# A change to a kernel

A Trainium2 kernel in raw Bass. Each change is traced through the code before it is run; then its result is given, and at the end why.

## The inputs

From the reference program:

~~~python
kernel_name = 'mk_prb_d1_jaxref_r4_a9d5df'
~~~

The reference program's inputs, by name, type and shape:

~~~text
L0_attn_x: float32 [8, 512, 256]
L0_attn_ln1_g: float32 [256]
L0_attn_ln1_b: float32 [256]
L0_attn_ln2_g: float32 [256]
L0_attn_ln2_b: float32 [256]
L0_attn_att_time_mix: float32 [1, 1, 256]
L0_attn_att_combined_mix: float32 [1, 1, 256]
L0_attn_time_decay: float32 [256]
L0_attn_time_first: float32 [256]
L0_attn_Wk: float32 [256, 256]
L0_attn_Wv: float32 [256, 256]
L0_attn_Wr: float32 [256, 256]
L0_attn_Wo: float32 [256, 256]
L0_attn_ffn_time_mix: float32 [1, 1, 256]
L0_attn_ffn_combined_mix: float32 [1, 1, 256]
L0_attn_Fk: float32 [1024, 256]
L0_attn_Fv: float32 [256, 1024]
L0_attn_Fr: float32 [256, 256]
L0_ffn_norm_weight: float32 [256]
L0_ffn_router_weight: float32 [16, 256]
L0_ffn_router_bias: float32 [16]
L0_ffn_fc1_weight: float32 [16, 1024, 256]
L0_ffn_fc1_bias: float32 [16, 1024]
L0_ffn_fc2_weight: float32 [16, 256, 1024]
L0_ffn_fc2_bias: float32 [16, 256]
~~~

## The kernel

This version passes the check below. Parts that the changes do not touch are left out, as marked.

~~~python
import numpy as np
import concourse.bass as bass
from concourse import mybir
from contextlib import ExitStack
F32, F32R, BF16, I32 = mybir.dt.float32, mybir.dt.float32r, mybir.dt.bfloat16, mybir.dt.int32
U32 = mybir.dt.uint32
ALU, ACT, AX = mybir.AluOpType, mybir.ActivationFunctionType, mybir.AxisListType
P = 128
NSEQ, T, C = 8, 512, 256
N = NSEQ * T
CC = C // P
TT = T // P
NT = N // P
H = 4 * C
HF = H // P
E, F, CAP = 16, 1024, N // 16
FF = F // P
HALVES = CAP // P
SEG = P // E
ROW = C + E
EPS = 1e-5
# ... lines 22 to 28 stand in the diff
TILE = PCOL + 1
DIAG = TILE + NT
NCONST = DIAG + 8
def build(nc, x, params, w_proj, w_fk, w_fv, router_w, router_b, fc1, fc1_b, fc2, fc2_b, const, bits_i, bits_f, out):
    rows = nc.dram_tensor("token_rows", (N, ROW), F32).ap()
    logit_rows = nc.dram_tensor("logit_rows", (NSEQ, E, T), F32).ap()
    index_rows = nc.dram_tensor("index_rows", (E, CAP), F32).ap()
    ctx = ExitStack()
    with ctx:
        def sb(name, shape, dt=F32):
            return ctx.enter_context(nc.sbuf_tensor(name, shape, dt))
        def sem(name):
            return ctx.enter_context(nc.semaphore(name))
        prm = sb("prm", [P, 11, CC])
        cst = sb("cst", [P, NCONST])
        bit_i = sb("bit_i", [P, 48], I32)
        bit_f = sb("bit_f", [P, 48])
# ... lines 46 to 51 stand in the diff
        rwn = sb("rwn", [P, CC, E])
        rb = sb("rb", [E, 1])
        gates = sb("gates", [P, NT * E])
        xsel = sb("xsel", [P, T])
        xs = sb("xs", [P, T])
        sgn = sb("sgn", [P, 8])
        cand = sb("cand", [P, 2], I32)
        rej = sb("rej", [P, 1], I32)
# ... lines 60 to 63 left out
        st2 = sb("st2", [P, TT, 6])
# ... lines 65 to 67 left out
        hr, h32 = ([sb(f"{n}{i}", [P, T]) for i in range(2)] for n in ("hr", "h"))
# ... lines 69 to 75 left out
        wproj_h, wproj_l = (round_take(5 * CC * C).rearrange("p (w c o) -> p w c o", w=5, c=CC) for _ in range(2))
        wfk_h, wfk_l = (round_take(CC * H).rearrange("p (c o) -> p c o", c=CC) for _ in range(2))
        wfv_h, wfv_l = (round_take(HF * C).rearrange("p (f o) -> p f o", f=HF) for _ in range(2))
        xm1_h, xm1_l, xm2_h, xm2_l, y_h, y_l = (round_take(CC * T).rearrange("p (c t) -> p c t", c=CC) for _ in range(6))
        h_h, h_l = ([round_take(T) for _ in range(3)] for _ in range(2))
# ... lines 81 to 86 left out
        zT_c = zT[:, :].rearrange("p (c n) -> p c n", c=CC)
# ... lines 88 to 94 left out
        x3p = take(CC * (T + 2)).rearrange("p (c t) -> p c t", c=CC)
        xres, obuf = (take(TT * C).rearrange("p (j c) -> p j c", j=TT) for _ in range(2))
        def chunks():
            return take(CC * T).rearrange("p (c t) -> p c t", c=CC)
        thf, x4T = chunks(), chunks()
        FFN_END = at[0]
        u, xm, ek, th, kv, num, den = (chunks() for _ in range(7))
        x1p = [take(CC * (T + 2)).rearrange("p (c t) -> p c t", c=CC) for _ in range(2)]
        x2T = kv
        ap = take(CC * (T + 1)).rearrange("p (c t) -> p c t", c=CC)
        bp = take(CC * (T + 1)).rearrange("p (c t) -> p c t", c=CC)
        z2 = x4T.rearrange("p c t -> p (c t)").rearrange("p (j c) -> p j c", j=TT)
# ... lines 107 to 117 left out
        lt, ex, pt, mt = (take(NT * E) for _ in range(4))
# ... lines 119 to 141 left out
        ps = [ctx.enter_context(nc.psum_tensor(f"pair{i}", [P, 2, T], F32)) for i in range(4)]
        K_, V_, R_, O_ = ps
        const_in, proj_in, fk_in, fv_in, router_in, b1_in = (sem(n) for n in (
            "const_in", "proj_in", "fk_in", "fv_in", "router_in", "b1_in"))
        x_in = [sem(f"x_in{g}") for g in range(4)]
        dve_done, act_done = sem("dve_done"), sem("act_done")
        zero_done, var_ready, rstd_ready, var2_ready, rstd2_ready = (sem(n) for n in (
            "zero_done", "var_ready", "rstd_ready", "var2_ready", "rstd2_ready"))
        arena_b, mixing_ready = sem("arena_b"), sem("mixing_ready")
        z_ready, zT_psum, zT_ready = sem("z_ready"), sem("zT_psum"), sem("zT_ready")
        lg_psum, lg_ready = sem("lg_psum"), sem("lg_ready")
        z_stored = [sem("z_stored0"), sem("z_stored1")]
        lg_stored = [sem("lg_stored0"), sem("lg_stored1")]
        xsel_in = sem("xsel_in")
        x1_ready, u1_ready, xm1_ready, u1_used = sem("x1_ready"), sem("u1_ready"), sem("xm1_ready"), sem("u1_used")
        k_done, r_done, v_done = sem("k_done"), sem("r_done"), sem("v_done")
        ek_ready, th_ready, v_used, th_used = sem("ek_ready"), sem("th_ready"), sem("v_used"), sem("th_used")
        y_ready, wo_done, x2_ready, x2tok = sem("y_ready"), sem("wo_done"), sem("x2_ready"), sem("x2tok")
        v2_ready, r2_ready, ln2_ready = sem("v2_ready"), sem("r2_ready"), sem("ln2_ready")
        z2_ready, z2T_done, u2_ready, xm2_ready = sem("z2_ready"), sem("z2T_done"), sem("u2_ready"), sem("xm2_ready")
        fr_done, thf_ready, fk_done, relu_done, hh_ready = (sem(n) for n in (
# ... lines 163 to 169 stand in the diff
        tok_psum, exp_ready, gates_ready, gates_stored = (sem(n) for n in (
            "tok_psum", "exp_ready", "gates_ready", "gates_stored"))
        sub_ready = sem("sub_ready")
        tail_cnt, tail_psum, onehots_ready, ids_psum = (sem(n) for n in (
            "tail_cnt", "tail_psum", "onehots_ready", "ids_psum"))
        ids_ready, ids_stored, idr_in, idT_psum, idx_ready = (sem(n) for n in (
            "ids_ready", "ids_stored", "idr_in", "idT_psum", "idx_ready"))
        w1_in, w2_in, b2_in = ([sem(f"{n}_in{i}") for i in range(2)] for n in ("w1", "w2", "b2"))
        idx_g_early, idx_g_ready, idx_s_ready = sem("idx_g_early"), sem("idx_g_ready"), sem("idx_s_ready")
        rows_in = [sem("rows_in0"), sem("rows_in1")]
        w1h_ready, w1l_ready, w2h_ready, w2l_ready = (sem(n) for n in ("w1h_ready", "w1l_ready", "w2h_ready", "w2l_ready"))
        xeT_psum, xeT_ready, xeh_ready, xel_ready = (sem(n) for n in ("xeT_psum", "xeT_ready", "xeh_ready", "xel_ready"))
        fc1_done, gelu_done, heh_ready, hel_ready, fc2_done, ye_ready, yg_ready = (sem(n) for n in (
            "fc1_done", "gelu_done", "heh_ready", "hel_ready", "fc2_done", "ye_ready", "yg_ready"))
        added = sem("added")
        def product3(o, wh, wl, xh, xl, start, stop):
            nc.tensor.matmul(o, wh, xh, start=start, stop=False)
            nc.tensor.matmul(o, wh, xl, start=False, stop=False)
            return nc.tensor.matmul(o, wl, xh, start=False, stop=stop)
        class Chain:
            def __init__(self, eng, s, per_round=()):
                self.eng, self.s, self.base, self.n = eng, s, 0, 0
                self.per_round = list(per_round)
            def step(self, ins):
                self.n += 1
                return ins.then_inc(self.s, 1)
            def join(self, behind=0):
                self.eng.wait_ge(self.s, self.base + (self.n - behind))
            def link(self, ins):
                self.step(ins)
                self.join()
                return ins
            def begin(self):
                self.start, self.base, self.n = self.base + self.n, 0, 0
                self.per, self.i = self.per_round.pop(0), 0
            def round(self, i):
                assert self.i == 0 or self.n == self.per, (self.n, self.per)
                self.base, self.n, self.i = self.start + i * self.per, 0, 1
            def end(self, rounds):
                assert self.n == self.per, (self.n, self.per)
                self.base, self.n = self.start + rounds * self.per, 0
        def after(eng, signal, value):
            if not (isinstance(value, int) and value <= 0):
                eng.wait_ge(signal, value)
        def tell(eng, ins, signal, value):
            ins.then_inc(signal, 1)
            eng.wait_ge(signal, value)
        def passes(eng, chain, body):
            chain.begin()
            with eng.Fori(0, (NSEQ - 2) // 2) as j:
                for k in range(2):
                    chain.round(2 * j + k)
                    body(1 + 2 * j + k, (1 + k) % 2)
            chain.round(NSEQ - 2)
            body(NSEQ - 1, (NSEQ - 1) % 2)
# ... lines 225 to 236 left out
        def last_of(i, n):
            return isinstance(i, int) and i == n - 1
# ... lines 239 to 246 left out
        def _(sp):
# ... lines 248 to 297 left out
            for k in range(2):
                sp.dma_start(b2[k], fc2_b[k:k + 1, :].to_broadcast([P, C])).then_inc(b2_in[k], 16)
            sp.wait_ge(out_ready, NSEQ)
            sp.dma_start(out_b[NSEQ - 1], obuf).then_inc(out_stored, 16)
            with sp.Fori(1, E // 2) as j:
                for k in range(2):
                    e = 2 * j + k
                    sp.wait_ge(w1l_ready, e - 1)
                    sp.dma_start(w1[k], fc1[bass.ds(e, 1), :, :, :].rearrange("e p c f -> (e p) c f")).then_inc(w1_in[k], 16)
                    sp.wait_ge(w2l_ready, e - 1)
                    sp.dma_start(w2[k], fc2[bass.ds(e, 1), :, :, :].rearrange("e p f d -> (e p) f d")).then_inc(w2_in[k], 16)
                    sp.wait_ge(ye_ready, e - 1)
                    sp.dma_start(b2[k], fc2_b[bass.ds(e, 1), :].to_broadcast([P, C])).then_inc(b2_in[k], 16)
        @block.gpsimd
        def _(pool):
            G = nc.gpsimd
            pool.wait_ge(zero_done, 1)
            pool.wait_ge(var_ready, 1)
# ... lines 316 to 333 stand in the diff
                early = isinstance(e, int) and e < 2
                after(pool, xel_ready, 0 if early else e - 1)
                G.tensor_copy(idx_g[:, k, :], idx[:, bass.ds(2 * e, 2)]).then_inc(idx_g_early if early else idx_g_ready, 1)
                pool.wait_ge(idx_ready, 1)
                pool.wait_ge(*((idx_g_early, e + 1) if early else (idx_g_ready, e - 1)))
                for h in range(HALVES):
                    G.indirect_dma_start(out=xe[k][:, h, :], out_offset=None, in_=rows,
                                         in_offset=bass.IndirectOffsetOnAxis(ap=idx_g[:, k, h:h + 1], axis=0)).then_inc(rows_in[k], 16)
            def scatter(e, k):
                pool.wait_ge(yg_ready, e + 1)
                if first_of(e):
                    pool.wait_ge(out_stored, 16 * NSEQ)
                after(pool, added, 2 * 16 * e)
                G.tensor_copy(idx_s[:, k, :], idx[:, bass.ds(2 * e, 2)]).then_inc(idx_s_ready, 1)
                pool.wait_ge(idx_ready, 1)
                pool.wait_ge(idx_s_ready, e + 2)
                for h in range(HALVES):
                    G.indirect_dma_start(out=out, out_offset=bass.IndirectOffsetOnAxis(ap=idx_s[:, k, h:h + 1], axis=0),
                                         in_=yg[k][:, h, :], in_offset=None, compute_op=ALU.add).then_inc(added, 16)
            def w1_low(e, k):
                pool.wait_ge(w1h_ready, e + 1)
                G.tensor_tensor(w1_l[k], w1[k], w1_h[k].bitcast(F32), ALU.subtract).then_inc(w1l_ready, 1)
# ... lines 356 to 361 left out
            G.tensor_copy(idx_s[:, 0, :], idx[:, 0:2]).then_inc(idx_s_ready, 1)
            gather(0, 0)
            w1_low(0, 0)
            experts(pool, slot)
            scatter(E - 1, 1)
# ... lines 367 to 373 stand in the diff
            ch.link(A.activation(decay[:, :], decay[:, :], ACT.Exp, scale=-1.0))
            A.activation(first[:, :], prm[:, FIRST, :], ACT.Exp).then_inc(mixing_ready, 1)
            act.wait_ge(router_in, 64)
            def stage_a(b, k, early):
                pair = (K_, V_)[k]
                act.wait_ge(zT_psum, b + 1)
                A.activation(zT_c[:, :, bass.ds(b * T, T)], pair[:, :, :], ACT.Copy).then_inc(zT_ready, 1)
                act.wait_ge(lg_psum, b + 1)
                if not early:
# ... lines 383 to 403 stand in the diff
                    if f < HF:
                        if f >= 2:
                            act.wait_ge(hh_ready, b * HF + f - 1)
                        act.wait_ge(fk_done, b * HF + f + 1)
                        A.activation(hr[f % 2][:, :], K_[:, f % 2, :], ACT.Relu).then_inc(relu_done, 1)
                    if f > 0:
                        act.wait_ge(relu_done, b * HF + f)
                        g = f - 1
                        if g >= 2:
                            act.wait_ge(hl_ready, b * HF + g - 1)
                        if g >= 3:
# ... lines 415 to 457 stand in the diff
                A.activation(w_h[k], w[k], ACT.Copy).then_inc(ready, 1)
            def w1_high(e, k):
                w_high(e, k, w1, w1_h, w1_in, fc1_done, w1h_ready)
            def w2_high(e, k):
                w_high(e, k, w2, w2_h, w2_in, fc2_done, w2h_ready)
            def rows_to_channels(e, k):
                act.wait_ge(xeT_psum, e + 1)
                after(act, xel_ready, e - 1)
                for c in range(CC):
                    last = A.activation(xeT[k][:, c, :], K_[:, k, c * CAP:(c + 1) * CAP], ACT.Copy,
                                        scale=prm[:, NORM_W, c:c + 1])
                last.then_inc(xeT_ready, 1)
            def gelu(e, fp):
# ... lines 471 to 473 left out
                for i in range(2):
                    last = A.activation(he[fp % 2][:, i, :], V_[:, fp % 2, i * CAP:(i + 1) * CAP], ACT.Gelu,
                                        bias=b1f[:, bass.ds(e * FF + 2 * fp + i, 1)])
                last.then_inc(gelu_done, 1)
            def slot(e, k):
                more = not last_of(e, E)
# ... lines 480 to 496 left out
        def _(pe):
            ch = Chain(pe, act_done, [0, 0, 0])
            M = nc.tensor
            pe.wait_ge(const_in, 32)
            def stage_a(b, k, early):
                pair = (K_, V_)[k]
# ... lines 503 to 505 left out
                for j in range(TT):
                    for c in range(CC):
                        last = M.transpose(pair[:, c, j * P:(j + 1) * P], zst[k][:, j, c * P:(c + 1) * P], ident)
                last.then_inc(zT_psum, 1)
                pe.wait_ge(zT_ready, b + 1)
                if early and k == 0:
                    pe.wait_ge(rwn_ready, 1)
                if not early:
                    pe.wait_ge(lg_ready, b - 1)
                for c in range(CC):
                    last = M.matmul(R_[0:E, k, :], rwn[:, c, :], zT_c[:, c, bass.ds(b * T, T)], start=(c == 0), stop=(c == CC - 1))
                last.then_inc(lg_psum, 1)
            pairs(pe, ch, NSEQ, stage_a)
            def total():
# ... lines 520 to 540 stand in the diff
                    o = slice(m * P, (m + 1) * P)
                    last = product3(O_[:, m, :], wfv_h[:, f, o], wfv_l[:, f, o], h_h[f % 3], h_l[f % 3],
                                    start=(f == 0), stop=(f == HF - 1))
                last.then_inc(h_used, 1)
# ... lines 545 to 559 stand in the diff
                                        start=(c == 0), stop=(c == CC - 1))
                    last.then_inc(fk_done, 1)
                    if search and f % 2 == 0:
                        step_total(b, f // 2)
                    if f >= 2:
                        hidden_out(b, f - 2)
                    if not search and f == 2:
                        tail_chosen()
                    if not search and f == 4:
                        tail_positions()
                if search:
                    step_total(b, 4)
                hidden_out(b, HF - 2)
                hidden_out(b, HF - 1)
            def step_total(b, i):
                if i < STEPS:
# ... lines 576 to 604 stand in the diff
                pe.wait_ge(tail_cnt, 1)
                M.matmul(V_[:, 1, 0:2], cst[:, BLOCK:BLOCK + P], cnt[:, 0:2], start=True, stop=True)
                M.matmul(V_[:, 1, 4:6], cst[:, TRI:TRI + P], cnt[:, 0:2], start=True, stop=True).then_inc(tail_psum, 1)
            def tail_chosen():
                pe.wait_ge(tail_cnt, 2)
                M.matmul(V_[:, 1, 0:1], cst[:, TRI:TRI + P], cnt[:, 0:1], start=True, stop=True).then_inc(tail_psum, 1)
            def tail_positions():
                pe.wait_ge(tail_cnt, 3)
# ... lines 613 to 628 stand in the diff
            for n in range(NT):
                for g in range(2):
# ... lines 631 to 637 stand in the diff
                pe.wait_ge(rows_in[k], 16 * (e - k) + 32)
                after(pe, xeT_ready, e - 1)
                for c in range(CC):
                    for h in range(HALVES):
                        last = M.transpose(K_[:, k, c * CAP + h * P:c * CAP + (h + 1) * P], xe[k][:, h, c * P:(c + 1) * P], ident)
                last.then_inc(xeT_psum, 1)
            def fc1_pair(e, k, fp):
# ... lines 645 to 649 left out
                for i in range(2):
                    f = slice((2 * fp + i) * P, (2 * fp + i + 1) * P)
                    for c in range(CC):
                        last = product3(V_[:, fp % 2, i * CAP:(i + 1) * CAP], w1_h[k][:, c, f], w1_l[k][:, c, f],
                                        xe_h[k][:, c, :], xe_l[k][:, c, :], start=(c == 0), stop=(c == CC - 1))
                last.then_inc(fc1_done, 1)
            def fc2_pair(e, k, fp):
# ... lines 657 to 659 left out
                for i in range(2):
                    for h in range(HALVES):
                        t = slice(h * P, (h + 1) * P)
                        last = product3((R_, O_)[k][:, h, 0:C], he_h[fp][:, i, t], he_l[fp][:, i, t],
# ... lines 664 to 685 left out
        def _(dve):
# ... lines 687 to 689 left out
            for g in range(4):
                dve.wait_ge(x_in[g], 16)
                for t in range(8 * g, 8 * g + 8):
                    ins = V.bn_stats(st[:, t, :], xall[:, t * C:(t + 1) * C])
            ch.link(ins)
            def moments(s, mean, dif, m2, var, tmp):
# ... lines 696 to 700 left out
                ch.link(V.scalar_tensor_tensor(var, m2, 1.0 / C, tmp, ALU.mult, ALU.add))
            moments(st, stat[:, 0, :], stat[:, 1, :], stat[:, 2, :], stat[:, 7, :], stat[:, 8, :])
            V.tensor_scalar(stat[:, 3, :], stat[:, 7, :], EPS, None, ALU.add).then_inc(var_ready, 1)
            dve.wait_ge(rstd_ready, 1)
            ch.link(V.tensor_tensor(stat[:, 8, :], stat[:, 7, :], stat[:, 4, :], ALU.mult))
            ch.link(V.tensor_tensor(stat[:, 8, :], stat[:, 8, :], stat[:, 4, :], ALU.mult))
            V.tensor_scalar(stat[:, 5, :], stat[:, 8, :], EPS, None, ALU.add).then_inc(var2_ready, 1)
            dve.wait_ge(const_in, 32)
# ... lines 709 to 714 stand in the diff
            ins.then_inc(rwn_ready, 1)
            dve.wait_ge(rstd2_ready, 1)
            ch.link(V.tensor_tensor(stat[:, 8, :], stat[:, 4, :], stat[:, 6, :], ALU.mult))
            ch.link(V.scalar_tensor_tensor(stat[:, 9, :], stat[:, 0, :], -1.0, stat[:, 8, :], ALU.mult, ALU.mult))
            def stage_a(b, k, early):
# ... lines 720 to 722 left out
                for j in range(TT):
                    t = b * TT + j
                    ins = V.tensor_scalar(zst[k][:, j, :], xall[:, bass.ds(t * C, C)], stat[:, 8, bass.ds(t, 1)],
                                          stat[:, 9, bass.ds(t, 1)], ALU.mult, ALU.add)
                ins.then_inc(z_ready, 1)
# ... lines 728 to 740 left out
            for k in range(2):
                dve.wait_ge(z_stored[k], 8 * NSEQ)
                dve.wait_ge(lg_stored[k], 8 * NSEQ)
# ... lines 744 to 750 left out
            V.tensor_scalar(junk[:, :], xsel[:, :], 0.0, None, ALU.is_ge, ALU.add, accum_out=cnt[:, 0:1]).then_inc(cnt_ready, 1)
            dve.wait_ge(total_done, 1)
            ch.link(V.tensor_scalar(sgn[:, 0:1], V_[:, 0, 0:1], float(CAP), None, ALU.is_ge))
            ch.step(V.tensor_scalar(sgn[:, 1:2], sgn[:, 0:1], 2.0, -1.0, ALU.mult, ALU.add))
            ch.link(V.tensor_scalar(sgn[:, 2:3], sgn[:, 0:1], float(CAP - (N - CAP + 1)), float(N - CAP + 1), ALU.mult, ALU.add))
            ch.step(V.tensor_scalar(xs[:, :], xsel[:, :], sgn[:, 1:2], None, ALU.mult))
            ch.link(V.tensor_copy(cand[:, 0:1], bit_i[:, 0:1]))
            def count():
                V.tensor_scalar(junk[:, :], xs[:, :], cand[:, 0:1].bitcast(F32), None, ALU.is_ge, ALU.add,
                                accum_out=cnt[:, 0:1]).then_inc(cnt_ready, 1)
            def decide(b, i):
                s = (b - 1) * STEPS + i
                dve.wait_ge(total_done, s + 2)
# ... lines 764 to 800 stand in the diff
                ch.join()
                ch.link(V.tensor_tensor(kv, num, den, ALU.mult))
# ... lines 803 to 825 stand in the diff
                tell(dve, V.tensor_tensor(x2T, V_[:, :, :], x1p[k][:, :, 1:T + 1], ALU.add), x2_ready, b + 1)
            def norm2(b):
# ... lines 828 to 834 stand in the diff
                dve.wait_ge(r2_ready, b + 1)
                tell(dve, V.scalar_tensor_tensor(sm[:, 6, :], sm[:, 0, :], -1.0, sm[:, 5, :], ALU.mult, ALU.mult), ln2_ready, b + 1)
            def threshold():
                ch.link(V.tensor_scalar(sgn[:, 3:4], cand[:, 0:1].bitcast(F32), sgn[:, 1:2], None, ALU.mult))
                ch.step(V.memset(sgn[:, 7:8], 1.0))
# ... lines 840 to 863 stand in the diff
            def per_token(v):
                return v.rearrange("p (n e) -> p n e", e=E)
            def over_experts(v):
                return v.unsqueeze(2).to_broadcast([P, NT, E])
            dve.wait_ge(tok_psum, 1)
            logits = V_[:, 0, :].rearrange("p (n e) -> p n e", e=E)
            ch.link(V.tensor_reduce(smx[:, 0, :], logits, AX.X, ALU.max))
            tell(dve, V.tensor_tensor(per_token(lt), logits, over_experts(smx[:, 0, :]), ALU.subtract), sub_ready, 1)
# ... lines 872 to 879 left out
            dve.wait_ge(exp_ready, 1)
# ... lines 881 to 907 left out
            for l in range(16):
                ch.step(V.tensor_scalar(place[:, l, :, :], per_token(pl), float(l), cst[:, PCOL:PCOL + 1], ALU.is_equal, ALU.mult))
                ins = V.tensor_scalar(onehot[:, :, :, l, :], ph.rearrange("p (n g e) -> p n g e", g=2, e=8), float(l), None, ALU.is_equal)
            ins.then_inc(onehots_ready, 1)
            ffn_end(NSEQ - 1)
            dve.wait_ge(ids_psum, 1)
            for g in range(2):
                ch.link(V.tensor_tensor(diag, V_[:, g, 0:256].rearrange("p (k e) -> p k e", e=8),
                                        cst[:, DIAG:DIAG + 8].unsqueeze(1).to_broadcast([P, 32, 8]), ALU.mult))
                ch.link(V.tensor_reduce(ids[:, g, :], diag, AX.X, ALU.add))
# ... lines 918 to 924 stand in the diff
                after(dve, fc1_done, 4 * (e - 1))
                tell(dve, V.tensor_copy(xe_h[k], xeT[k]), xeh_ready, e + 1)
                V.tensor_tensor(xe_l[k], xeT[k], xe_h[k].bitcast(F32), ALU.subtract).then_inc(xel_ready, 1)
            def split_hidden(e, fp):
# ... lines 929 to 932 left out
                V.tensor_tensor(he_l[fp], he[fp % 2], he_h[fp].bitcast(F32), ALU.subtract).then_inc(hel_ready, 1)
            def w2_low(e, k):
                dve.wait_ge(w2h_ready, e + 1)
                V.tensor_tensor(w2_l[k], w2[k], w2_h[k].bitcast(F32), ALU.subtract).then_inc(w2l_ready, 1)
            def result(e, k):
# ... lines 938 to 942 left out
                for h in range(HALVES):
                    ins = V.tensor_scalar(yg[k][:, h, :], ye[:, h, :], gate[:, k, h:h + 1], None, ALU.mult)
                tell(dve, ins, yg_ready, e + 1)
            def slot(e, k):
                more = not last_of(e, E)
# ... lines 948 to 961 left out
def kernel(**inputs):
    import concourse.bacc as bacc
    from concourse.bass_utils import run_bass_kernel_spmd
    A = {k: np.asarray(v) for k, v in inputs.items()}
# ... lines 966 to 1010 left out
~~~

## The check

Each version is built for the chip and then run in the instruction-level simulator with its race detector on. The run must end, and the outputs must be finite and agree with the reference within bounds. A version can fail by a data race, a semaphore race, a deadlock, NaN or inf, wrong values, a read of memory that it has not written, or a refusal by the build. The simulator fills memory that was never written with NaN and refuses most reads of bytes that still belong to an earlier tile.

## Change 1, to the kernel above

~~~diff
--- before.py
+++ after.py
@@ -22,7 +22,7 @@
 K_CLAMP = 60.0
 MAG_BITS = 31
 STEPS = 5
-DVE_PASS = 39
+DVE_PASS = 35
 (LN1_G, LN1_B, LN2_G, LN2_B, TM1, CM1, TM2, CM2, DECAY, FIRST, NORM_W) = range(11)
 IDENT, BLOCK, TRI = 0, P, 2 * P
 PCOL = 3 * P
@@ -46,6 +46,7 @@
         ident = cst[:, IDENT:IDENT + P]
         shift1 = sb("shift1", [P, CC])
         shift2 = sb("shift2", [P, CC])
+        gain1, bias1, gain2, bias2 = (sb(n, [P, CC]) for n in ("gain1", "bias1", "gain2", "bias2"))
         decay = sb("decay", [P, CC])
         first = sb("first", [P, CC])
         rw = sb("rw", [P, CC, E])
@@ -163,7 +164,8 @@
             "fr_done", "thf_ready", "fk_done", "relu_done", "hh_ready"))
         hl_ready, h_used = sem("hl_ready"), sem("h_used")
         clamp_ready = sem("clamp_ready")
-        x3_ready, rwn_ready = sem("x3_ready"), sem("rwn_ready")
+        rwn_ready, x4_part = sem("rwn_ready"), sem("x4_part")
+        xm1_lo, xm2_lo, y_lo = sem("xm1_lo"), sem("xm2_lo"), sem("y_lo")
         x4_ready, x4tok, out_ready = sem("x4_ready"), sem("x4tok"), sem("out_ready")
         xres_in, out_stored = sem("xres_in"), sem("out_stored")
         cnt_ready, total_done = sem("cnt_ready"), sem("total_done")
@@ -316,18 +318,42 @@
             G.tensor_tensor(stat[:, 4, :], stat[:, 3, :], negh[:, :], ALU.pow).then_inc(rstd_ready, 1)
             pool.wait_ge(var2_ready, 1)
             G.tensor_tensor(stat[:, 6, :], stat[:, 5, :], negh[:, :], ALU.pow).then_inc(rstd2_ready, 1)
+            def low(lo, v, hi, ready, value, done):
+                pool.wait_ge(ready, value)
+                G.tensor_tensor(lo, v, hi.bitcast(F32), ALU.subtract).then_inc(done, 1)
+            def xm1_low(b):
+                for c in range(CC):
+                    low(xm1_l[:, c, :], xm[:, c, :], xm1_h[:, c, :], xm1_ready, CC * b + c + 1, xm1_lo)
+            def xm2_low(b):
+                for c in range(CC):
+                    low(xm2_l[:, c, :], xm[:, c, :], xm2_h[:, c, :], xm2_ready, CC * b + c + 1, xm2_lo)
+            def y_low(b):
+                low(y_l[:, :, :], kv, y_h[:, :, :], y_ready, b + 1, y_lo)
+            def hidden_low(b):
+                for f in range(HF):
+                    low(h_l[f % 3], h32[f % 2][:, :], h_h[f % 3], hh_ready, b * HF + f + 1, hl_ready)
+            def residual2(b):
+                pool.wait_ge(x4_part, b + 1)
+                G.tensor_tensor(x4T, x4T, x3p[:, :, 1:T + 1], ALU.add).then_inc(x4_ready, 1)
             def rstd2(b):
                 pool.wait_ge(v2_ready, b + 1)
                 G.tensor_tensor(sm[:, 5, :], sm[:, 4, :], negh[:, 0:TT], ALU.pow).then_inc(r2_ready, 1)
-            def hidden_low(b):
-                for f in range(HF):
-                    pool.wait_ge(hh_ready, b * HF + f + 1)
-                    G.tensor_tensor(h_l[f % 3], h32[f % 2][:, :], h_h[f % 3].bitcast(F32), ALU.subtract).then_inc(hl_ready, 1)
+            xm1_low(0)
+            y_low(0)
+            xm1_low(1)
             rstd2(0)
-            with pool.Fori(1, NSEQ) as b:
+            xm2_low(0)
+            def one(b, k):
                 hidden_low(b - 1)
+                y_low(b)
+                if not last_of(b, NSEQ):
+                    xm1_low(b + 1)
+                residual2(b - 1)
                 rstd2(b)
+                xm2_low(b)
+            passes(pool, Chain(pool, dve_done, [0]), one)
             hidden_low(NSEQ - 1)
+            residual2(NSEQ - 1)
             pool.wait_ge(gates_stored, 16 * TT)
             pool.wait_ge(idx_ready, 1)
             def gather(e, k):
@@ -367,7 +393,7 @@
             pool.wait_ge(added, 2 * 16 * E)
         @block.scalar
         def _(act):
-            ch = Chain(act, act_done, [0, 2])
+            ch = Chain(act, act_done, [0, 0])
             A = nc.scalar
             act.wait_ge(const_in, 32)
             ch.link(A.activation(decay[:, :], prm[:, DECAY, :], ACT.Exp))
@@ -383,21 +409,20 @@
                     act.wait_ge(lg_stored[k], 8 * (b - k))
                 A.activation(lgs[k], R_[0:E, k, :], ACT.Identity, bias=rb[:, 0:1]).then_inc(lg_ready, 1)
             pairs(act, ch, NSEQ, stage_a)
-            def mix_in(b, k):
-                for c in range(CC):
-                    ch.step(A.activation(x1p[k][:, c, 1:T + 1], zT_c[:, c, bass.ds(b * T, T)], ACT.Identity,
-                                         scale=prm[:, LN1_G, c:c + 1], bias=prm[:, LN1_B, c:c + 1]))
-                ch.join()
-                for c in range(CC):
-                    last = A.activation(u[:, c, :], x1p[k][:, c, 1:T + 1], ACT.Copy, scale=prm[:, TM1, c:c + 1])
-                last.then_inc(u1_ready, 1)
-            def attention(b):
+            def mix_in(b, k, i):
+                c, z = i // 2, zT_c[:, i // 2, bass.ds(b * T, T)]
+                if i % 2 == 0:
+                    A.activation(x1p[k][:, c, 1:T + 1], z, ACT.Identity, scale=prm[:, LN1_G, c:c + 1], bias=prm[:, LN1_B, c:c + 1])
+                else:
+                    A.activation(u[:, c, :], z, ACT.Identity, scale=gain1[:, c:c + 1], bias=bias1[:, c:c + 1]).then_inc(u1_ready, 1)
+            def keys(b):
                 act.wait_ge(clamp_ready, b + 1)
                 A.activation(ek, ek, ACT.Exp).then_inc(ek_ready, 1)
+            def receptance(b):
                 act.wait_ge(r_done, b + 1)
                 after(act, y_ready, b)
                 A.activation(th, R_[:, :, :], ACT.Tanh, scale=0.5).then_inc(th_ready, 1)
-            def ffn(b):
+            def ffn(b, between):
                 act.wait_ge(fr_done, b + 1)
                 A.activation(thf, R_[:, :, :], ACT.Tanh, scale=0.5).then_inc(thf_ready, 1)
                 for f in range(HF + 1):
@@ -415,43 +440,50 @@
                             act.wait_ge(h_used, b * HF + g - 2)
                         A.activation(h32[g % 2][:, :], hr[g % 2][:, :], ACT.Square)
                         A.activation(h_h[g % 3], hr[g % 2][:, :], ACT.Square).then_inc(hh_ready, 1)
-                    if last_of(b, NSEQ) and f == 1:
-                        act.wait_ge(sub_ready, 1)
-                        A.activation(ex, lt, ACT.Exp).then_inc(exp_ready, 1)
+                    between(f)
             def norm2(b):
                 act.wait_ge(ln2_ready, b + 1)
-                after(act, z2T_done, b)
+                after(act, x4tok, b)
                 for j in range(TT):
-                    last = A.activation(z2[:, j, :], K_[:, j // 2, (j % 2) * C:(j % 2 + 1) * C], ACT.Identity,
+                    last = A.activation(z2[:, j, :], O_[:, j // 2, (j % 2) * C:(j % 2 + 1) * C], ACT.Identity,
                                         scale=sm[:, 5, j:j + 1], bias=sm[:, 6, j:j + 1])
                 last.then_inc(z2_ready, 1)
                 act.wait_ge(z2T_done, b + 1)
                 after(act, x4_ready, b)
+                act.wait_ge(xm1_ready, CC * (b + (1 if last_of(b, NSEQ) else 2)))
                 for c in range(CC):
-                    last = A.activation(x3p[:, c, 1:T + 1], V_[:, c, :], ACT.Identity,
-                                        scale=prm[:, LN2_G, c:c + 1], bias=prm[:, LN2_B, c:c + 1])
-                last.then_inc(x3_ready, 1)
-                act.wait_ge(x3_ready, b + 1)
-                after(act, xm2_ready, b)
-                for c in range(CC):
-                    last = A.activation(u[:, c, :], x3p[:, c, 1:T + 1], ACT.Copy, scale=prm[:, TM2, c:c + 1])
-                last.then_inc(u2_ready, 1)
+                    A.activation(x3p[:, c, 1:T + 1], O_[:, c, :], ACT.Identity, scale=prm[:, LN2_G, c:c + 1], bias=prm[:, LN2_B, c:c + 1])
+                    A.activation(u[:, c, :], O_[:, c, :], ACT.Identity, scale=gain2[:, c:c + 1], bias=bias2[:, c:c + 1]).then_inc(u2_ready, 1)
             act.wait_ge(arena_b, 1)
-            mix_in(0, 0)
-            attention(0)
-            mix_in(1, 1)
+            for i in range(2 * CC):
+                mix_in(0, 0, i)
+            keys(0)
+            receptance(0)
+            act.wait_ge(xm1_ready, CC)
+            for i in range(2 * CC):
+                mix_in(1, 1, i)
+            keys(1)
             norm2(0)
+            receptance(1)
             def one(b, k):
-                attention(b)
-                last_one = isinstance(b, int)
-                if not last_one:
-                    act.wait_ge(x2_ready, b)
-                    act.wait_ge(xm1_ready, b + 1)
-                    mix_in(b + 1, 1 - k)
-                ffn(b - 1)
+                more = not last_of(b, NSEQ)
+                def between(f):
+                    if more and 3 <= f < 3 + 2 * CC:
+                        if f == 3:
+                            act.wait_ge(xm2_ready, CC * b)
+                        mix_in(b + 1, 1 - k, f - 3)
+                ffn(b - 1, between)
+                if more:
+                    keys(b + 1)
                 norm2(b)
+                if more:
+                    receptance(b + 1)
+            def softmax(f):
+                if f == 1:
+                    act.wait_ge(sub_ready, 1)
+                    A.activation(ex, lt, ACT.Exp).then_inc(exp_ready, 1)
             passes(act, ch, one)
-            ffn(NSEQ - 1)
+            ffn(NSEQ - 1, softmax)
             def w_high(e, k, w, w_h, w_in, used, ready):
                 act.wait_ge(w_in[k], 8 * (e - k) + 16)
                 after(act, used, 4 * (e - 1))
@@ -520,21 +552,28 @@
                 return M.matmul(V_[:, 0, 0:1], cst[:, BLOCK:BLOCK + P], cnt[:, 0:1], start=True, stop=True)
             pe.wait_ge(cnt_ready, 1)
             total().then_inc(total_done, 1)
-            def project(w, out_pair, sig):
+            def project(w, x_h, x_l, pair, ready, lo_ready, count, sig, per_chunk=True):
+                for m in range(CC):
+                    o = slice(m * P, (m + 1) * P)
+                    for c in range(CC):
+                        if m == 0:
+                            pe.wait_ge(ready, count - (CC - 1 - c if per_chunk else 0))
+                        M.matmul(pair[:, m, :], wproj_h[:, w, c, o], x_h[:, c, :], start=(c == 0), stop=False)
+                        M.matmul(pair[:, m, :], wproj_l[:, w, c, o], x_h[:, c, :], start=False, stop=False)
+                pe.wait_ge(lo_ready, count)
                 for m in range(CC):
                     for c in range(CC):
-                        o = slice(m * P, (m + 1) * P)
-                        last = product3(out_pair[:, m, :], wproj_h[:, w, c, o], wproj_l[:, w, c, o],
-                                        *(v[:, c, :] for v in ((y_h, y_l) if w == 3 else (xm2_h, xm2_l) if w == 4 else (xm1_h, xm1_l))),
-                                        start=(c == 0), stop=(c == CC - 1))
+                        last = M.matmul(pair[:, m, :], wproj_h[:, w, c, m * P:(m + 1) * P], x_l[:, c, :], start=False, stop=(c == CC - 1))
                 last.then_inc(sig, 1)
-            def kvr(b):
-                pe.wait_ge(xm1_ready, b + 1)
-                after(pe, z2_ready, b)
-                project(0, K_, k_done)
-                project(2, R_, r_done)
-                after(pe, u2_ready, b)
-                project(1, V_, v_done)
+            def key(b):
+                after(pe, relu_done, HF * (b - 1))
+                project(0, xm1_h, xm1_l, K_, xm1_ready, xm1_lo, CC * (b + 1), k_done)
+            def receptance(b):
+                after(pe, thf_ready, b - 1)
+                project(2, xm1_h, xm1_l, R_, xm1_ready, xm1_lo, CC * (b + 1), r_done)
+            def value(b):
+                after(pe, out_ready, b - 1)
+                project(1, xm1_h, xm1_l, V_, xm1_ready, xm1_lo, CC * (b + 1), v_done)
             def hidden_out(b, f):
                 pe.wait_ge(hl_ready, b * HF + f + 1)
                 for m in range(CC):
@@ -545,15 +584,14 @@
             def ffn(b, search):
                 if not search:
                     tail_tokens()
-                pe.wait_ge(xm2_ready, b + 1)
                 if search:
                     pe.wait_ge(th_ready, b + 2)
-                project(4, R_, fr_done)
+                project(4, xm2_h, xm2_l, R_, xm2_ready, xm2_lo, CC * (b + 1), fr_done)
                 for f in range(HF):
                     if f >= 2:
                         pe.wait_ge(relu_done, b * HF + f - 1)
                     elif search and f == 0:
-                        pe.wait_ge(ek_ready, b + 2)
+                        pe.wait_ge(clamp_ready, b + 2)
                     for c in range(CC):
                         o = slice(f * P, (f + 1) * P)
                         last = product3(K_[:, f % 2, :], wfk_h[:, c, o], wfk_l[:, c, o], xm2_h[:, c, :], xm2_l[:, c, :],
@@ -576,29 +614,28 @@
                     pe.wait_ge(cnt_ready, b * STEPS + i + 2)
                     total().then_inc(total_done, 1)
             def attention_out(b):
-                pe.wait_ge(y_ready, b + 1)
-                project(3, V_, wo_done)
+                project(3, y_h, y_l, V_, y_ready, y_lo, b + 1, wo_done, per_chunk=False)
             def to_tokens(pair, src, sig):
                 for j in range(TT):
                     for c in range(CC):
                         last = M.transpose(pair[:, j // 2, (j % 2) * C + c * P:(j % 2) * C + (c + 1) * P],
                                            src[:, c, j * P:(j + 1) * P], ident)
                 last.then_inc(sig, 1)
-            def x4_tokens(b):
+            def x4_tokens(b, pair):
                 pe.wait_ge(x4_ready, b + 1)
-                pe.wait_ge(thf_ready, b + 1)
-                to_tokens(R_, x4T, x4tok)
-            def norm2(b):
+                to_tokens(pair, x4T, x4tok)
+            def x2_tokens(b):
                 pe.wait_ge(x2_ready, b + 1)
-                after(pe, relu_done, HF * b)
-                to_tokens(K_, x2T, x2tok)
+                after(pe, x4_part, b)
+                to_tokens(O_, x2T, x2tok)
+            def z2_channels(b):
                 pe.wait_ge(z2_ready, b + 1)
                 for c in range(CC):
                     for j in range(TT):
-                        last = M.transpose(V_[:, c, j * P:(j + 1) * P], z2[:, j, c * P:(c + 1) * P], ident)
+                        last = M.transpose(O_[:, c, j * P:(j + 1) * P], z2[:, j, c * P:(c + 1) * P], ident)
                 last.then_inc(z2T_done, 1)
             def tail_tokens():
-                pe.wait_ge(x3_ready, NSEQ)
+                pe.wait_ge(out_ready, NSEQ - 1)
                 for q in range(TT):
                     last = M.transpose(V_[:, 0, q * P:(q + 1) * P], xsel[:, q * P:(q + 1) * P], ident)
                 last.then_inc(tok_psum, 1)
@@ -613,16 +650,30 @@
                 for q in range(TT):
                     last = M.transpose(V_[:, 0, q * P:(q + 1) * P], pos[:, q * P:(q + 1) * P], ident)
                 last.then_inc(tail_psum, 1)
-            kvr(0)
-            pe.wait_ge(ek_ready, 1)
+            key(0)
+            receptance(0)
+            value(0)
             attention_out(0)
-            norm2(0)
+            pe.wait_ge(clamp_ready, 1)
+            key(1)
+            x2_tokens(0)
+            pe.wait_ge(th_ready, 1)
+            receptance(1)
+            z2_channels(0)
+            value(1)
             def one(b, k):
-                kvr(b)
+                more = not last_of(b, NSEQ)
                 ffn(b - 1, True)
                 attention_out(b)
-                x4_tokens(b - 1)
-                norm2(b)
+                if more:
+                    key(b + 1)
+                x2_tokens(b)
+                if more:
+                    receptance(b + 1)
+                x4_tokens(b - 1, V_)
+                z2_channels(b)
+                if more:
+                    value(b + 1)
             passes(pe, ch, one)
             ffn(NSEQ - 1, False)
             pe.wait_ge(onehots_ready, 1)
@@ -631,7 +682,7 @@
                     e8 = slice(g * 8, g * 8 + 8)
                     last = M.matmul(V_[:, g, 0:256], onehot[:, n, g, :, :].rearrange("p k e -> p (k e)"), place[:, :, n, e8], start=(n == 0), stop=(n == NT - 1))
             last.then_inc(ids_psum, 1)
-            x4_tokens(NSEQ - 1)
+            x4_tokens(NSEQ - 1, R_)
             pe.wait_ge(idr_in, 16)
             M.transpose(K_[:, 1, 0:2 * E], idr, cst[0:2 * E, IDENT:IDENT + 2 * E]).then_inc(idT_psum, 1)
             def rows_to_channels(e, k):
@@ -709,6 +760,8 @@
             for sh, tm, cm in ((shift1, TM1, CM1), (shift2, TM2, CM2)):
                 ch.link(V.tensor_scalar(sh[:, :], prm[:, tm, :], -1.0, 1.0, ALU.mult, ALU.add))
                 ch.link(V.tensor_tensor(sh[:, 0:1], sh[:, 0:1], prm[:, cm, 0:1], ALU.add))
+            for out_, norm, tm in ((gain1, LN1_G, TM1), (bias1, LN1_B, TM1), (gain2, LN2_G, TM2), (bias2, LN2_B, TM2)):
+                ch.step(V.tensor_tensor(out_[:, :], prm[:, norm, :], prm[:, tm, :], ALU.mult))
             dve.wait_ge(router_in, 64)
             for c in range(CC):
                 ins = V.tensor_scalar(rwn[:, c, :], rw[:, c, :], prm[:, NORM_W, c:c + 1], None, ALU.mult)
@@ -764,37 +817,45 @@
                 ch.link(V.tensor_scalar(rej[:, :], V_[:, 0, 0:1], sgn[:, 2:3], bit_f[:, bass.ds(s, 1)], ALU.is_lt, ALU.mult))
                 ch.link(V.scalar_tensor_tensor(cand[:, 0:1], rej[:, :], bit_i[:, bass.ds(s + 1, 1)], cand[:, 0:1],
                                                ALU.bitwise_xor, ALU.bitwise_xor))
-            def mix(b, src, u, shift, cm, hi, lo, ready):
-                ch.step(V.scalar_tensor_tensor(xm[:, 0, :], src[:, 0, 0:T], shift[:, 0:1], u[:, 0, :], ALU.mult, ALU.add))
+            def mix(b, src, u_ready, shift, cm, hi, ready):
+                dve.wait_ge(u_ready, CC * b + 1)
+                ch.link(V.scalar_tensor_tensor(xm[:, 0, :], src[:, 0, 0:T], shift[:, 0:1], u[:, 0, :], ALU.mult, ALU.add))
+                V.tensor_copy(hi[:, 0, :], xm[:, 0, :]).then_inc(ready, 1)
+                dve.wait_ge(u_ready, CC * b + 2)
                 ch.link(V.scalar_tensor_tensor(xm[:, 1, :], src[:, 1, 0:T], shift[:, 1:2], u[:, 1, :], ALU.mult, ALU.add))
                 ch.link(V.scalar_tensor_tensor(xm[:, 1, :], src[:, 1, 2:T + 2], prm[:, cm, 1:2], xm[:, 1, :], ALU.mult, ALU.add))
-                ch.link(V.tensor_copy(hi[:, :, :], xm))
-                tell(dve, V.tensor_tensor(lo[:, :, :], xm, hi[:, :, :].bitcast(F32), ALU.subtract), ready, b + 1)
-            def wkv(b, search):
+                V.tensor_copy(hi[:, 1, :], xm[:, 1, :]).then_inc(ready, 1)
+            def clamp(b):
                 dve.wait_ge(k_done, b + 1)
                 V.tensor_scalar(ek, K_[:, :, :], K_CLAMP, None, ALU.min).then_inc(clamp_ready, 1)
+            def scan(state, c, v):
+                ch.step(V.tensor_tensor_scan(state[:, c, 1:T + 1], decay[:, c:c + 1].to_broadcast([P, T]), v[:, c, :], 0.0, ALU.mult, ALU.add))
+            def scan_keys(b):
                 dve.wait_ge(ek_ready, b + 1)
+                for c in range(CC):
+                    scan(bp, c, ek)
+            def wkv(b, search):
                 dve.wait_ge(v_done, b + 1)
                 ch.link(V.tensor_tensor(kv, ek, V_[:, :, :], ALU.mult))
                 if search:
                     count()
                 for c in range(CC):
-                    ch.step(V.tensor_tensor_scan(ap[:, c, 1:T + 1], decay[:, c:c + 1].to_broadcast([P, T]), kv[:, c, :], 0.0, ALU.mult, ALU.add))
-                    ch.step(V.tensor_tensor_scan(bp[:, c, 1:T + 1], decay[:, c:c + 1].to_broadcast([P, T]), ek[:, c, :], 0.0, ALU.mult, ALU.add))
+                    scan(ap, c, kv)
+                for c in range(CC):
+                    ch.step(V.scalar_tensor_tensor(den[:, c, :], ek[:, c, :], first[:, c:c + 1], bp[:, c, 0:T], ALU.mult, ALU.add))
                 if search:
                     decide(b, 0)
                     count()
                 ch.join()
                 for c in range(CC):
                     ch.step(V.scalar_tensor_tensor(num[:, c, :], kv[:, c, :], first[:, c:c + 1], ap[:, c, 0:T], ALU.mult, ALU.add))
-                    ch.step(V.scalar_tensor_tensor(den[:, c, :], ek[:, c, :], first[:, c:c + 1], bp[:, c, 0:T], ALU.mult, ALU.add))
                 if search:
                     decide(b, 1)
                     count()
                 ch.join()
+                ch.step(V.reciprocal(den, den))
                 dve.wait_ge(th_ready, b + 1)
                 ch.step(V.scalar_tensor_tensor(num, th, 1.0, num, ALU.add, ALU.mult))
-                ch.step(V.reciprocal(den, den))
                 if search:
                     decide(b, 2)
                     count()
@@ -803,23 +864,20 @@
                 if search:
                     decide(b, 3)
                     count()
-                after(dve, wo_done, b)
-                ch.link(V.tensor_copy(y_h[:, :, :], kv))
+                V.tensor_copy(y_h[:, :, :], kv).then_inc(y_ready, 1)
                 if search:
                     decide(b, 4)
-                tell(dve, V.tensor_tensor(y_l[:, :, :], kv, y_h[:, :, :].bitcast(F32), ALU.subtract), y_ready, b + 1)
             def mix1(b, k):
-                dve.wait_ge(u1_ready, b + 1)
-                mix(b, x1p[k], u, shift1, CM1, xm1_h, xm1_l, xm1_ready)
+                after(dve, xm2_lo, CC * (b - 1))
+                mix(b, x1p[k], u1_ready, shift1, CM1, xm1_h, xm1_ready)
             def ffn_end(b):
                 dve.wait_ge(h_used, HF * (b + 1))
                 dve.wait_ge(thf_ready, b + 1)
-                ch.link(V.scalar_tensor_tensor(x4T, thf, 1.0, O_[:, :, :], ALU.add, ALU.mult))
-                tell(dve, V.tensor_tensor(x4T, x4T, x3p[:, :, 1:T + 1], ALU.add), x4_ready, b + 1)
-            def ffn_out(b):
+                V.scalar_tensor_tensor(x4T, thf, 1.0, O_[:, :, :], ALU.add, ALU.mult).then_inc(x4_part, 1)
+            def ffn_out(b, pair):
                 dve.wait_ge(x4tok, b + 1)
                 dve.wait_ge(xres_in, 16 * b + 16)
-                tell(dve, V.tensor_tensor(obuf.rearrange("p (a j) c -> p a (j c)", a=2), R_[:, :, :],
+                tell(dve, V.tensor_tensor(obuf.rearrange("p (a j) c -> p a (j c)", a=2), pair[:, :, :],
                                         xres.rearrange("p (a j) c -> p a (j c)", a=2), ALU.add), out_ready, b + 1)
             def residual1(b, k):
                 dve.wait_ge(wo_done, b + 1)
@@ -828,7 +886,7 @@
                 dve.wait_ge(x2tok, b + 1)
                 after(dve, z2_ready, b)
                 for j in range(TT):
-                    ins = V.bn_stats(st2[:, j, :], K_[:, j // 2, (j % 2) * C:(j % 2 + 1) * C])
+                    ins = V.bn_stats(st2[:, j, :], O_[:, j // 2, (j % 2) * C:(j % 2 + 1) * C])
                 ch.link(ins)
                 moments(st2, sm[:, 0, :], sm[:, 1, :], sm[:, 2, :], sm[:, 3, :], sm[:, 7, :])
                 V.tensor_scalar(sm[:, 4, :], sm[:, 3, :], EPS, None, ALU.add).then_inc(v2_ready, 1)
@@ -840,24 +898,34 @@
                 ch.step(V.tensor_scalar(gt, xsel[:, :], sgn[:, 3:4], None, ALU.is_gt, ALU.add, accum_out=cnt[:, 0:1]))
                 tell(dve, V.tensor_scalar(eq, xsel[:, :], sgn[:, 3:4], None, ALU.is_equal, ALU.add, accum_out=cnt[:, 1:2]), tail_cnt, 1)
             def mix2(b):
-                dve.wait_ge(u2_ready, b + 1)
-                mix(b, x3p, u, shift2, CM2, xm2_h, xm2_l, xm2_ready)
+                dve.wait_ge(xm1_lo, CC * (b + (1 if last_of(b, NSEQ) else 2)))
+                mix(b, x3p, u2_ready, shift2, CM2, xm2_h, xm2_ready)
             dve.wait_ge(mixing_ready, 1)
             mix1(0, 0)
+            clamp(0)
+            scan_keys(0)
             wkv(0, False)
+            dve.wait_ge(xm1_lo, CC)
             mix1(1, 1)
             residual1(0, 0)
+            clamp(1)
             norm2(0)
+            scan_keys(1)
             mix2(0)
             def one(b, k):
+                more = not last_of(b, NSEQ)
                 wkv(b, True)
-                if not isinstance(b, int):
+                if more:
                     mix1(b + 1, 1 - k)
                 ffn_end(b - 1)
                 residual1(b, k)
-                ffn_out(b - 1)
+                if more:
+                    clamp(b + 1)
                 norm2(b)
-                if last_of(b, NSEQ):
+                ffn_out(b - 1, V_)
+                if more:
+                    scan_keys(b + 1)
+                else:
                     threshold()
                 mix2(b)
             passes(dve, ch, one)
@@ -918,7 +986,7 @@
             tell(dve, V.scalar_tensor_tensor(idf, ids[:, :, 16:32], float(P), ids[:, :, 0:16], ALU.mult, ALU.add), ids_ready, 1)
             dve.wait_ge(idT_psum, 1)
             V.tensor_copy(idx[:, :], K_[:, 1, 0:2 * E]).then_inc(idx_ready, 1)
-            ffn_out(NSEQ - 1)
+            ffn_out(NSEQ - 1, R_)
             def split_rows(e, k):
                 dve.wait_ge(xeT_ready, e + 1)
                 V.tensor_copy(gate[:, k, :], xe[k][:, :, bass.ds(e + C, 1)].rearrange("p h o -> p (h o)"))
~~~

### Trace

1. Hunks in order.
- `DVE_PASS` 39 to 35.
- New `gain1..bias2`, [P,2] fp32 each.
- Semaphores: `x3_ready` goes; `x4_part`, `xm1_lo`, `xm2_lo`, `y_lo` come.
- Pool: takes over the low halves (`xm1_l`, `xm2_l`, `y_l`) and the second residual add.
- ACT: chain [0,0]; `mix_in` in four pieces inside `ffn`; `keys` and `receptance` split; norm2 reads `O_` instead of `K_`/`V_`.
- PE: `project` does high products, then low; `key`/`receptance`/`value` are issued a sequence ahead; token transposes move to `O_`, `V_`, `R_`.
- DVE: gains; `mix` signals per chunk; `clamp`/`scan_keys` leave `wkv`; `y_ready` moves onto the `y_h` copy; `ffn_end` loses its add; `ffn_out` takes a pair.

2. Does 35 agree with the steps of one pass? Two mixes have three links each, 6. `wkv`: kv 1, ap scans 2, den 2, num 2, reciprocal 1, num by th 1, final kv 1, so 10. `scan_keys` has 2. Five `decide` calls have two links each, 10. norm2 has one link plus moments. The old total was 8+13+10+1+1 plus moments = 39, which gives moments 6. The new total is 6+10+2+10+1+6 = 35. The last body has fewer, but no `round` follows it. The ACT and Pool chains take no step in a pass, so their 0 holds.

3. Gains: `prm` times `prm` in SBUF on DVE, legal, 32 bytes per partition. DVE writes them before `rwn_ready`; PE waits for that before its first logit matmul, and ACT then waits on `lg_psum`. They are written before `mix_in` reads them.

4. `xm`, shared by two mixes and Pool. `mix1(2)` in pass 1 waits `xm2_lo` 2, so `xm2_low(0)` is done. `mix2(1)` waits `xm1_lo` 6, so `xm1_low(2)` is done. In the last pass `mix2(7)` waits 16, all of them. `xm1_h` is rewritten by `mix1(b+1)` after `wkv(b)` waited `v_done` b+1, which PE raises after its last use. `xm2_h` is rewritten after `u2_ready`, which follows `z2T_done`, itself behind ffn(b-1) on PE. Ordered.

5. `u` and `x3p`. `mix_in(b+1)` waits `xm2_ready` 2b, so mix2(b-1) has read `u`. ACT `norm2(b)` waits `xm1_ready` 2(b+2); for b=7 it waits only 16. Is mix2(6) then finished? `ln2_ready` 8 comes from DVE norm2(7), behind mix2(6), so yes. Pool's read of `x3p` is covered by `after(act, x4_ready, b)`.

6. `O_`. `x2_tokens(b)` waits `x4_part` b, so `ffn_end(b-1)` has read the accumulated sum. ffn(b) writes `O_` again after `xm2_ready` 2(b+1), which follows both `u2_ready` increments and so both ACT reads. Closed.

7. Prologue and pass 1 for deadlock. `receptance(0)` on ACT needs `r_done` 1; mix_in(1) needs `xm1_ready` 2; DVE mix1(1) gives 4 after wkv(0); Pool does `y_low(0)` before `xm1_low(1)`, and `y_ready` 1 precedes mix1(1). `key(1)` gets `xm1_lo` 4, and clamp(1), keys(1), norm2(0), `z2T_done` 1 and mix2(0) follow. In pass 1 Pool's order hidden_low(0), y_low(1), xm1_low(2), residual2(0), rstd2(1), xm2_low(1) matches DVE's order wkv(1), mix1(2), ffn_end(0), residual1(1), norm2(1), mix2(1). `ffn_out(0)` gives `out_ready` 1, which `value(2)` needs. No cycle appears.

8. `project`: the groups of m=0 and m=1 are open together, but each lies in its own bank, so neither start clears the other's bits.

9. `V_`, pass b=1. `wkv(1)` reads V_ in the kv product, and only then raises `cnt_ready`, so `total()` writes `V_[:, 0, 0:1]` safely. The five counts bring `cnt_ready` to 6; `step_total(0, 4)` waits 0*5+4+2 = 6 and raises `total_done` to 6.
The end of `wkv` is now `V.tensor_copy(y_h[:, :, :], kv).then_inc(y_ready, 1)` followed by `decide(b, 4)`. With s = 4, `decide` waits `total_done` 6 and then runs `ch.link(V.tensor_scalar(rej[:, :], V_[:, 0, 0:1], ...))`. That read of bank 0 of `V_` is issued after the instruction that carries `y_ready` 2.

10. Who writes that bank next? PE goes from `step_total(0, 4)` through `hidden_out(0, 6)` and `hidden_out(0, 7)` to `attention_out(1)`, which is `project(3, y_h, y_l, V_, y_ready, y_lo, b + 1, wo_done, per_chunk=False)`. At m=0, c=0 it waits only `y_ready` 2, then issues a matmul with start=True over all 512 columns of `V_[:, 0, :]`, column 0 included. `y_lo` is awaited only after the high products of both m.
Does anything else order the DVE read before it? The hidden_out waits are on `hl_ready`, from Pool, fed by ACT's `hh_ready`; ACT's ffn(0) waits on `fr_done`, `fk_done`, `hl_ready`, `h_used` and `xm2_ready` 2, all ahead of `decide(1, 4)`. `clamp_ready` 2 is from the prologue. `cnt_ready` 6 is raised before the `y_h` copy. So no edge runs from the fifth `decide` to PE.
In the old text the `y_l` subtraction carried `y_ready` and stood after `decide(b, 4)`; moving the signal to `y_h` dropped that edge.

11. Could time alone hide it? The copy's completion releases PE at about the moment DVE starts the small read; late hidden work on PE may push the matmul back, but nothing forces that. The Trainium skill's PSUM page has a TensorE write and a VectorE read on one bank and quadrant at once raise a collision, with wrong data for the reader. If the write lands first, `rej` compares a partial projection with the threshold count and one candidate bit goes wrong.

12. Other `V_` uses. x4_tokens(b-1, V_) follows x2_tokens, which waited `x2_ready`, so residual1 has read V_. `value(b+1)` waits `out_ready` b. `tail_tokens` waits `out_ready` 7. The `R_` write of x4_tokens(7) follows `x4_ready` 8, behind DVE's wait on `thf_ready` 8. All ordered.

13. `th`, `kv`, `y_l`. receptance(b) on ACT waits `y_ready` b, behind the read of `th`. residual1 overwrites kv after `wo_done`, which PE raises after `y_lo`. z2 over x4T waits `x4tok` b. Closed.

14. Weighing: counts, buffers and the wait graph hold in the printed lines. One fault stands: from pass 1 onward, DVE's read of `V_[:, 0, 0:1]` in `decide(b, 4)` and PE's write of the same bank in `attention_out(b)` are unordered. The missing edge exists on every schedule, so a race detector should report it before a wrong threshold shows in the output. The forecast is a data race on PSUM.

Verdict before the run: it fails with a data race (chance of passing: 6 in 100).

### Result

The version failed with a data race.

~~~text
PsumBankConflict: PSUM bank conflict (core 0): PE WRITE(pair1) and the earlier DVE READ(pair1) both use PSUM bank 2, partitions 0-31, and nothing orders them: the earlier instruction is DVE instruction #179 and engine PE is only synchronized with DVE instructions through #178.
Prior Instruction I-3411 : DVE TensorScalarPtr out=[dt.int32@rej_set:[[1, 128], [1, 1]]] in=[dt.float32@pair1_set:[[1024, 128], [1, 1]], dt.float32@sgn_set+2:[[8, 128], [1, 1]], dt.float32@bit_f_set:R[DVE_tmp_3412][[48, 128], [1, 1]]] op0=AluOpType.is_lt reverse0=False op1=AluOpType.mult reverse1=False apply_transpose=False is_tensor_scalar_addr=False is_scalar_tensor_tensor=False is_tensor_tensor_scan=False negate_second_output=False  update:S[dve_done]++1
Current Instruction I-1641 :  PE Matmult wait:S[y_ready]>=R[PE_tmp_1465] out=[dt.float32@pair1_set:[[1024, 128], [1, 512]]] in=[dt.float32r@rounded_set+17408:[[22528, 128], [1, 512]], dt.float32r@rounded_set+1536:[[22528, 128], [1, 128]]] start_tensor_calc=True stop_tensor_calc=False tile_size=(128, 128) tile_position=(0, 0) 
~~~

## Trying a fix

Steps 9 and 10 of the trace found this fault. DVE instruction #179 is the TensorScalarPtr into `rej` from `pair1`, the read in `decide(b, 4)`. The PE Matmult waiting on `y_ready` opens `attention_out(b)`, and its wait covers DVE only through #178, the `y_h` copy.

~~~diff
--- before.py
+++ after.py
@@ -865,7 +865,6 @@
                     decide(b, 3)
                     count()
+                    decide(b, 4)
                 V.tensor_copy(y_h[:, :, :], kv).then_inc(y_ready, 1)
-                if search:
-                    decide(b, 4)
             def mix1(b, k):
                 after(dve, xm2_lo, CC * (b - 1))
~~~

Both instructions of `decide(b, 4)` are links, so the read of `V_` is complete before the copy that carries `y_ready` is issued. The step count stays 35. The new wait for the fifth total before `y_ready` closes no cycle: `step_total(b - 1, 4)` and the hidden work ahead of it need only signals raised before this point. What remains is some second race that the first message hid. Chance of passing: 85 in 100.

The patched version passed the check.

The run confirms that the read in `decide(b, 4)` now lies ahead of `y_ready` with `DVE_PASS` at 35; the patched version was not run on a chip. The patch cures the fault but orders slightly more than PE needs: the `y_h` copy, and with it `y_ready` and Pool's `y_low`, now also waits for the `cand` update. In the passes that search, letting the `rej` read carry `y_ready`, behind a completed `y_h` copy, would be narrower; that was not tried, and `wkv(0, False)`, which has no `decide`, would still need the signal on the copy.

## Why change 1 failed

The deciding rule, that two engines' accesses to one PSUM bank and quadrant must be ordered, stands in the message and in the Trainium skill's PSUM page. Before the change, the late place of `y_ready`, on the `y_l` subtraction, protected the read. By that page a chip would be exposed too, to a collision or to a partial projection read as the total. Whether the two overlap in time on a chip was not run.

The trace in hindsight. The forecast was right. Steps 9 and 10 decided it, and their counts of 6 for `cnt_ready` and `total_done` in pass 1 hold.
Step 4's "`mix2(7)` waits 16, all of them" holds: the wait is `CC * (b + 1)`, 16 for b=7, and the eight `xm1_low` calls raise `xm1_lo` twice each.
Step 2's 6 for moments was inferred from the old total, its lines being left out; the patched version passed with 35, which supports it.

To carry over. When a semaphore increment moves to an earlier instruction, list every access on that engine between the old and the new place, and check that each consumer of the semaphore whose later accesses conflict with one of them, in the same bytes or in the same PSUM bank and quadrant, still has an edge behind it, through this semaphore or another.
